# A change to a kernel

A Trainium2 kernel in raw Bass. Each change is traced through the code before it is run; then its result is given, and at the end why.

## The inputs

From the reference program:

~~~python
kernel_name = 'mk_recurrent_d2_jaxref_r8_cf61c7'
~~~

The reference program's inputs, by name, type and shape:

~~~text
L0_attn_x: float32 [1, 1024, 512]
L0_attn_Wqk_w: float32 [128, 512]
L0_attn_Wqk_b: float32 [128]
L0_attn_Wv_w: float32 [64, 512]
L0_attn_Wv_b: float32 [64]
L0_attn_Wo_w: float32 [512, 64]
L0_attn_Wo_b: float32 [512]
L0_ffn_W_base: float32 [512, 512]
L0_ffn_b_base: float32 [512]
L0_ffn_W_router: float32 [8, 512]
L0_ffn_A: float32 [8, 16, 512]
L0_ffn_B: float32 [8, 512, 16]
L1_attn_Wq: float32 [4096, 512]
L1_attn_Wk: float32 [1024, 512]
L1_attn_Wv: float32 [1024, 512]
L1_attn_Wo: float32 [512, 4096]
L1_attn_q_norm_w: float32 [128]
L1_attn_k_norm_w: float32 [128]
L1_ffn_w_up_codes: int32 [704512]
L1_ffn_w_up_absmax: float32 [11008]
L1_ffn_b_up: float32 [1376]
L1_ffn_w_up_lora_a: float32 [512, 16]
L1_ffn_w_up_lora_b: float32 [16, 1376]
L1_ffn_w_down_codes: int32 [704512]
L1_ffn_w_down_absmax: float32 [11008]
L1_ffn_b_down: float32 [512]
L1_ffn_w_down_lora_a: float32 [1376, 16]
L1_ffn_w_down_lora_b: float32 [16, 512]
~~~

## The kernel

This version passes the check below. Parts that the changes do not touch are left out, as marked.

~~~python
import math
import numpy as np
import concourse.bass as bass
from concourse import mybir
from contextlib import ExitStack
F32 = mybir.dt.float32
F32R = mybir.dt.float32r
I32 = mybir.dt.int32
ALU = mybir.AluOpType
ACT = mybir.ActivationFunctionType
AX = mybir.AxisListType
P = 128
TOK, D = 1024, 512
NT, KT = TOK // P, D // P
# ... lines 15 to 18 left out
FT = -(-FF // P)
LN_EPS, RMS_EPS = 1e-5, 1e-6
WQK_H, WQK_L = 0, 2048
WBASE_H, WBASE_L = 4096, 6144
NVAR = 256
WVAR_H, WVAR_L = 8192, 9216
WEXP_H, WEXP_L = 10240, 10752
# ... lines 26 to 28 left out
UNITS, HEADS = 4, 4
NBX = UNITS * NT
# ... lines 31 to 35 left out
PT = 16384
OT = 19456
# ... lines 38 to 43 left out
C_ID = 0
# ... lines 45 to 65 left out
L0_CHUNKS = (_cut(0, WQK_H, WQK_L, 2048, RAWC) + _cut(2048, WVAR_H, WVAR_L, KT * NVAR, 512)
             + _cut(3072, WBASE_H, WBASE_L, 2048, RAWC) + _cut(5120, WEXP_H, WEXP_L, 512, 512)
# ... lines 68 to 72 left out
DELTA_AT = {0: (3,), 1: (4,), 2: (5,), 3: (6,), 4: (7,), 5: (8,), 6: (9, 10)}
QK_FIRST = ((0, 0), (2, 0), (2, 1))
QK_THEN = ((1, 0), (3, 0), (3, 1), (0, 1), (1, 1))
# ... lines 76 to 93 stand in the diff
    return [(kind, s - d) for d, kind in enumerate(("OS", "OH", "WO", "LS", "LA", "XT")) if first <= s - d < last]
# ... lines 95 to 112 stand in the diff
M_END = _k
H_AT = {}
for _i in sorted((i for i in M_AT if i[0] in ("X", "OH", "XT")), key=M_AT.get):
    H_AT[_i] = len(H_AT)
# ... lines 117 to 120 left out
def block_of(n):
    return ORDER[n % NT]
def slot_items(n):
    j = n % NT
    nk = block_of(n) + 1
    s1, s2, kv = n + 1 < STEPS, n + 2 < STEPS, n + NT < STEPS
    seq = []
    def put(*names, when=True):
        if when:
            seq.extend(names)
    def keys(*kbs):
        put(*[("T", kb) for kb in kbs if kb < nk])
    def weights(kind, *ks):
        put(*[("CH", kind, k) for k in ks], when={"K": j == 0 < n and kv, "W": j == 1, "Q": j == 5 and kv}[kind])
# ... lines 135 to 164 left out
    else:
# ... lines 166 to 178 left out
        weights("Q", 0, 1)
# ... lines 180 to 183 left out
        put("WO")
# ... lines 185 to 188 left out
        weights("Q", 2, 3)
# ... lines 190 to 196 left out
    return seq
T_LN0, T_OUT = 0, 24
TAIL_HIGH = {0: ("Q", 0, 2), 1: ("Q", 0, 3)}
TAIL_LOW = {1: ("Q", 0, 2), 2: ("Q", 0, 3)}
KV_STEP = (1, 2, 3, 4, 6, 7, 8, 9)
SC_STEP = (2, 3, 4, 5, 7, 8, 9, 10)
KT_STEP = (3, 4, 5, 6, 8, 9, 10, 11)
# ... lines 204 to 210 stand in the diff
        seq += [(kind, b) for b, step in enumerate(steps) if step == k]
    return seq
TAIL = [x for k in range(TAIL_STEPS) for x in tail_items(k)]
T_AT = {}
for _x in TAIL:
    if _x[0] in ("OS", "OH", "XT", "KT", "KV", "QT"):
        T_AT[_x] = T_OUT + len(T_AT)
# ... lines 218 to 226 stand in the diff
EX_BASE = EX_PRO + 4
C_PRO = {("K", 0, 0): 0, ("K", 0, 1): 1, ("Q", 0, 0): 2, ("Q", 0, 1): 3, ("Q", 0, 2): 4, ("Q", 0, 3): 5,
         ("K", 1, 0): 6, ("K", 1, 1): 7}
def _tables():
    t, s, w, pv = T_BASE, S_BASE, W_BASE, PV_BASE
    c = len(C_PRO)
    sq = 8
    at = {}
    for k in range(4):
        at[-3, ("CH", "Q", k)] = C_PRO["Q", 0, k]
    for k in range(2):
        at[0, ("CH", "K", k)] = C_PRO["K", 1, k]
    for n in range(STEPS):
        for x in slot_items(n):
            if x in ("PKV", "WO", "UP") or x[0] in ("T", "FA"):
# ... lines 242 to 287 left out
def hold(eng, sem, value, passed):
    eng.wait_ge(sem, value)
    if not isinstance(value, int):
        eng.sem_inc(passed, 1)
class Tally:
    def __init__(self, eng, sem, passed):
        self.eng, self.sem, self.passed, self.base, self.n = eng, sem, passed, 0, 0
# ... lines 295 to 297 left out
    def settle(self):
        hold(self.eng, self.sem, self.base + self.n, self.passed)
# ... lines 300 to 305 left out
def program(nc, x, w0, w1, codes, absmax, lora, consts, rows, rel, out):
    with ExitStack() as ctx:
        def sb(name, shape, dt=F32):
            return ctx.enter_context(nc.sbuf_tensor(name, shape, dt))
        def sem(name):
            return ctx.enter_context(nc.semaphore(name))
        x1_dram = nc.dram_tensor("x1_scratch", (TOK, D), F32, kind="Internal").ap()
        wd_dram = nc.dram_tensor("dequantised", (P, FT * 1024), F32, kind="Internal").ap()
        XT = sb("XT", [P, 2, KT, TOK], F32R)
# ... lines 315 to 325 left out
        C = sb("C", [P, NCONST])
# ... lines 327 to 336 left out
        ST = sb("ST", [P, 2, 6])
# ... lines 338 to 343 left out
        MS = sb("MS", [P, 5])
# ... lines 345 to 347 left out
        LA = DQ[:, :, :].rearrange("p a n -> p (a n)")
        HN = LA[:, 0:1024]
# ... lines 350 to 368 left out
        IDENT = C[:, C_ID:C_ID + P]
        S = [ctx.enter_context(nc.psum_tensor(f"S{k}", [P, 1024], F32)) for k in range(2)]
        T = [ctx.enter_context(nc.psum_tensor(f"T{k}", [P, 512], F32)) for k in range(2)]
        VB = ctx.enter_context(nc.psum_tensor("VB", [P, 512], F32))
        WB = ctx.enter_context(nc.psum_tensor("WB", [P, 512], F32))
# ... lines 374 to 388 left out
        m_full = sem("m_full")
        m_free = sem("m_free")
        s_full = sem("s_full")
        s_free = sem("s_free")
        w_full = sem("w_full")
        w_free = sem("w_free")
# ... lines 395 to 404 left out
        hn_ready = sem("hn_ready")
        m_high = sem("m_high")
# ... lines 407 to 451 left out
        p_passed = sem("p_passed")
# ... lines 453 to 481 left out
        def r(off, n, p=P):
            return R[0:p, off:off + n]
        def rf(off, n, p=P):
            return R[0:p, off:off + n].bitcast(F32)
        @block.sync
        def _(sp):
# ... lines 488 to 535 left out
            w1_first("Q", 0, 0)
            w1_first("Q", 0, 1)
            for t in range(EARLY):
                store_x1(t)
            w1_first("Q", 0, 2)
            w1_first("Q", 0, 3)
            sp.wait_ge(pv_done, PV_BASE - 1)
            for t in range(EARLY, NT):
# ... lines 544 to 547 left out
            for t in range(EARLY, NT):
# ... lines 549 to 559 left out
            def load_codes(g, i):
                if isinstance(g, int):
                    cc = (LOOP * g + i) // 4
# ... lines 563 to 569 stand in the diff
                    sp.dma_start(CODES, codes[bass.ds(g * (4 * P) + i // 4 * P, P), :]).then_inc(in_codes, 16)
            def slot(g, i):
                jj = i % 4
# ... lines 573 to 582 left out
                if not isinstance(g, int) or known < STEPS - NT:
                    if j == 2:
                        w1_next("Q", g, i + 3, 0)
                        w1_next("Q", g, i + 3, 1)
                    if j == 5:
                        w1_next("Q", g, i, 2)
                        w1_next("Q", g, i, 3)
# ... lines 590 to 652 left out
        def _(pool):
            e = nc.gpsimd
            ch = Tally(pool, p_chain, p_passed)
            def low_half(q, hi, lo, n, np_=P):
                hold(pool, w_high, q + 1, p_passed)
                e.tensor_tensor(r(lo, n, np_), RAW[0:np_, q % 2, 0:n], rf(hi, n, np_), ALU.subtract).then_inc(split, 1)
# ... lines 659 to 712 left out
            for t in range(NT):
                hn = HN[:, t * P:(t + 1) * P].rearrange("p (n r) -> p n r", r=RANK0)
                weight = RT[:, 7, t * NEXP:(t + 1) * NEXP].unsqueeze(2).to_broadcast([P, NEXP, RANK0])
                e.tensor_tensor(hn, hn, weight, ALU.mult).then_inc(hn_ready, 1)
            def shift0(u):
                hold(pool, max_done, 16 + u, p_passed)
                hold(pool, m_full, M_AT["SH", u - 1] + 1, p_passed)
                rows_ = SHF.rearrange("p (b h n) -> p b h n", b=4, h=HEADS)
                hi = r(PT, 16)
# ... lines 722 to 724 left out
                e.tensor_tensor(rows_[:, :, :, 25], MX[:, :].rearrange("p (b h) -> p b h", b=4), hi, ALU.subtract)\
                    .then_inc(shift_ready, 1)
            def add_bias0(t):
                hold(pool, w_free, W_AT["F", t] + 1, p_passed)
                g = G[:, t * D:(t + 1) * D]
                e.tensor_tensor(g, g, ROWS[:, R_BB:R_BB + D], ALU.add).then_inc(y_ready, 1)
            def gate0(t):
                hold(pool, y_tanh, t + 1, p_passed)
# ... lines 733 to 735 left out
            def w1_low(kind, group, k):
                q = QL1 + C_PRO[kind, group, k]
                hold(pool, w_high, q + 1, p_passed)
                hold(pool, w_full, W_AT["F", NT - 1] + 1, p_passed)
# ... lines 740 to 746 stand in the diff
            for x in range(NBX):
                if x == FILL_X:
# ... lines 749 to 751 left out
                for it in unit_items(x):
                    if it[0] == "MM" and it[2] == PAIRS - 1:
                        shift0(it[1])
                    elif it[0] == "HN":
# ... lines 756 to 758 left out
                    elif it[0] == "WO":
# ... lines 760 to 762 left out
            for k in range(TAIL_STEPS):
                if k in TAIL_LOW:
                    w1_low(*TAIL_LOW[k])
                for kind, t in tail_items(k):
                    if kind == "WO":
# ... lines 768 to 826 left out
        def _(act):
            e = nc.scalar
            act.wait_ge(in_const, 16)
            def high_xt(k, t):
                act.wait_ge(t_full, k + 1)
                e.activation(XT[:, 0, :, t * P:(t + 1) * P], T[k % 2][:, :].rearrange("p (k n) -> p k n", k=KT),
                             ACT.Copy).then_inc(t_act, 1)
            def high_half(q, hi, n, np_=P, count=None):
                act.wait_ge(in_raw[q % 2], 16 * (q // 2 + 1) if count is None else count)
                e.activation(r(hi, n, np_), RAW[0:np_, q % 2, 0:n], ACT.Copy).then_inc(w_high, 1)
# ... lines 837 to 840 left out
            def qk_halves(i, blk, bank):
# ... lines 842 to 845 left out
                e.activation(r(PT + i % 2 * 512, 512), bank[:, :], ACT.Identity, bias=C[:, C_BQK + blk:C_BQK + blk + 1])\
# ... lines 847 to 854 left out
            for t in range(NT):
                k = T_A["VAR", t]
                act.wait_ge(t_full, k + 1)
                e.activation(HN[:, t * P:(t + 1) * P], T[k % 2][:, 64:192], ACT.Copy).then_inc(t_act, 1)
# ... lines 859 to 865 left out
            def exp0(x, p):
                act.wait_ge(st_full, 2 * x + p + 1)
# ... lines 868 to 879 stand in the diff
                    act.wait_ge(gate_done, t - 1)
                e.activation(TMP[t % 2], G[:, t * D:(t + 1) * D], ACT.Tanh, scale=0.5).then_inc(y_tanh, 1)
# ... lines 882 to 888 stand in the diff
                act.wait_ge(in_raw[q % 2], 16 * (q // 2 + 1))
                e.activation(w1_view(kind, k, W_H), raw_view(kind, q), ACT.Copy).then_inc(w_high, 1)
# ... lines 891 to 898 stand in the diff
                        exp0(x, it[1])
                    elif it[0] == "X":
                        high_hn(it[1])
                    elif it[0] == "HN":
# ... lines 903 to 909 stand in the diff
                    elif it[0] == "XT":
                        k, t = M_AT[it], it[1]
                        act.wait_ge(m_full, k + 1)
                        e.activation(XT[:, 0, :, t * P:(t + 1) * P], T[k % 2][:, :].rearrange("p (k n) -> p k n", k=KT),
                                     ACT.Copy).then_inc(m_high, 1)
# ... lines 915 to 918 left out
                if x == FILL_X:
                    tanh0(NT - 1)
            sums0(UNITS - 1)
            def sum_squares(m, wcount, k):
                act.wait_ge(w_full, wcount)
                for a in range(4):
                    e.activation(JUNK[:, m % 2 * 5 + a, :], WB[:, a * HD:(a + 1) * HD], ACT.Square,
                                 accum_out=SQ[:, m % 2, a:a + 1]).then_inc(squares, 1)
                return k
            def squares_k(m, tcount, tk):
                act.wait_ge(t_full, tcount)
                e.activation(JUNK[:, m % 2 * 5 + 4, :], tk[:, 0:HD], ACT.Square, accum_out=SQ[:, m % 2, 4:5]).then_inc(squares, 1)
                e.activation(VS[:, (m - 2) % 4, :], tk[:, HD:2 * HD], ACT.Copy).then_inc(t_act, 1)
            def high_q(m, tq, bq):
                act.wait_ge(t_full, tq)
                e.activation(r(QT + m % 2 * 1024, 512), bq[:, :], ACT.Copy, scale=QKW[:, 0:1]).then_inc(t_act, 1)
            def high_k(group, b, tk, bk):
                act.wait_ge(t_full, tk)
                e.activation(kv(group, b * P, P), bk[:, 0:P], ACT.Copy, scale=QKW[:, 1:2]).then_inc(t_act, 1)
# ... lines 938 to 942 left out
            for s in range(TAIL_STEPS):
                for x in tail_items(s):
# ... lines 945 to 948 left out
                    elif kind == "OH":
                        high_on(b, T_AT[x], t_full, t_act)
# ... lines 951 to 957 stand in the diff
                        e.activation(JUNK[:, b % 2 * 5 + 4, :], T[k % 2][:, 0:HD], ACT.Square,
                                     accum_out=SQK[:, 0, b:b + 1]).then_inc(squares0, 1)
                        e.activation(kv(0, 2 * TOK + b * P, P), T[k % 2][:, HD:2 * HD], ACT.Copy).then_inc(t_act, 1)
# ... lines 961 to 971 left out
            def lines(g, i, part):
                jj = i % 4
                todo = {(1, 0): (0, 1), (1, 1): (2,), (2, 0): (3, 4), (2, 1): (5,), (3, 0): (6,), (3, 1): (7,)}
                for ln in todo.get((jj, part), ()):
                    chunk = g * 4 + i // 4
                    to = {0: 1, 4: 2}.get(ln, 3)
# ... lines 978 to 985 left out
                    e.activation(DQ[:, to, :], CODES, ACT.Copy, scale=sc, bias=bi).then_inc(line, 1)
            def slot(g, i):
# ... lines 988 to 990 left out
                for it in slot_items(known):
                    if it[0] == "T":
# ... lines 993 to 996 left out
                        e.activation(r(PT + AT[i, ("PV", kb)] % 3 * 1024, 512), T[AT[known, it] % 2][:, :],
                                     ACT.Copy).then_inc(t_act, 1)
# ... lines 999 to 1002 left out
                    elif it == "WO":
                        act.wait_ge(t_act, at(g, i, "WO"))
# ... lines 1005 to 1013 left out
                    elif it == "E":
                        act.wait_ge(pv_done, at(g, i, ("PV", block_of(i))) + 1)
                        e.activation(r(OT + i % 2 * 1024, 512), VB[:, :], ACT.Copy).then_inc(ot_high, 1)
                    elif it[0] == "CH":
# ... lines 1018 to 1022 left out
                        elif c == 0:
                            act.wait_ge(t_full, at(g, i - 1, "WO") + 1)
                        act.wait_ge(in_raw[(QL1 + AT[known, it]) % 2], raw_count(g, i, it))
                        e.activation(w1_view(kind, c, W_H), raw_view(kind, QL1 + AT[known, it]), ACT.Copy).then_inc(w_high, 1)
                    elif it[0] == "FA":
# ... lines 1028 to 1030 left out
                        e.activation(r(dst, n, STACK), T[AT[known, it] % 2][0:STACK, 0:n], ACT.Copy).then_inc(t_act, 1)
                    elif it == "FB":
                        act.wait_ge(in_lora, 16 * 12)
                        e.activation(r(BU, FT * P, STACK), RAWF[0:STACK, 0:FT * P], ACT.Copy).then_inc(stack_high, 1)
                        e.activation(r(BD, D, STACK), VSF[0:STACK, :], ACT.Copy).then_inc(stack_high, 1)
# ... lines 1036 to 1043 left out
            def high_tile(j):
                act.wait_ge(delta_added, 2 * max(j, FT - 1 if j == FT - 2 else 0) + 2)
                e.activation(tile(FW_HI[j]), STAGE[j % 4], ACT.Copy).then_inc(fw_high, 1)
# ... lines 1047 to 1076 left out
        def _(dve):
            e = nc.vector
            ch = Tally(dve, v_chain, v_passed)
            def stats(t, src):
                k = t % 2
                ch.link(e.bn_stats(ST[:, k, :], src))
                e.bn_aggr(MV[:, k, :], ST[:, k, :]).then_inc(var_ready, 1)
# ... lines 1084 to 1089 left out
            def low_xt(k, t):
                dve.wait_ge(t_act, k + 1)
                e.tensor_tensor(XT[:, 1, :, t * P:(t + 1) * P], T[k % 2][:, :].rearrange("p (k n) -> p k n", k=KT),
                                XT[:, 0, :, t * P:(t + 1) * P].bitcast(F32), ALU.subtract).then_inc(t_free, 1)
# ... lines 1094 to 1103 left out
            e.tensor_tensor(MS[:, 4:5], lk, MS[:, 0:1], ALU.subtract).then_inc(masks_ready, 1)
# ... lines 1105 to 1126 left out
            def join_parts(i, blk, nt):
                dve.wait_ge(qk_part, i + 1)
                high = MS[:, 1:2] if blk < 2 else MS[:, 3:4]
# ... lines 1130 to 1142 left out
            def max0(x):
                dve.wait_ge(s_full, x + 1)
                e.tensor_reduce(MX[:, x:x + 1], S[x % 2][:, :], AX.X, ALU.max, negate=True).then_inc(max_done, 1)
# ... lines 1146 to 1163 left out
            e.tensor_tensor(by_e(1), by_e(0), over_e(RT[:, 3, 0:NT]), ALU.subtract).then_inc(row_ready, 1)
# ... lines 1165 to 1202 left out
            hi = r(PT + 1024, 16)
# ... lines 1204 to 1206 left out
            e.tensor_tensor(rows_[:, :, :, 25], MX[:, :].rearrange("p (b h) -> p b h", b=4), hi, ALU.subtract)\
                .then_inc(shift_ready, 1)
            qk(7, *QK_THEN[4])
            def max1(u, j):
                qb, c, heads = pair_rows(j)
                for i in range(2):
                    k, x = M_AT["MM", u, j] + i, qb * HEADS + heads[i]
                    dve.wait_ge(m_full, k + 1)
                    e.tensor_reduce(MH[:, u % 2, c, x:x + 1], T[k % 2][:, :], AX.X, ALU.max, negate=True)\
                        .then_inc(m_free, 1)
            def join_halves(u):
                dve.wait_ge(m_free, M_AT["MM", u, PAIRS - 1] + 2)
                dve.wait_ge(shift_ready, u)
                e.tensor_tensor(MX[:, :], MH[:, u % 2, 0, :], MH[:, u % 2, 1, :], ALU.min).then_inc(max_done, 1)
            def add_shift(u):
                k = M_AT["SH", u]
# ... lines 1223 to 1232 stand in the diff
                sums = T[k % 2][:, 0:256].rearrange("p (h e) -> p h e", h=H0)
                ch.link(e.reciprocal(RS[:, t % 2, :], sums[:, :, E0]))
                on = ON[:, t % 2, :].rearrange("p (h c e) -> p h c e", c=2, h=H0)
                if t in (2, 3):
                    dve.wait_ge(m_full, M_AT["OH", t - 2] + 1)
# ... lines 1238 to 1241 left out
                                       ALU.mult, ALU.mult).then_inc(on_ready, 1)
                e.scalar_tensor_tensor(on[:, :, 1, :], sums[:, :, 0:E0], -1.0 / math.sqrt(H0 * E0), inv,
# ... lines 1244 to 1256 stand in the diff
                dve.wait_ge(x1_ready, t + 1)
                if t >= 2:
                    dve.wait_ge(xn_ready, NT + t - 1)
                stats(NT + t, X1[t])
            def apply_x1(t):
                if t in (2, 3):
                    dve.wait_ge(m_full, M_AT["XT", t - 2] + 1)
                elif t == 4:
# ... lines 1265 to 1272 stand in the diff
                        max1(it[1], it[2])
                        if it[2] == PAIRS - 1:
# ... lines 1275 to 1277 left out
                    elif it[0] == "X":
                        low_hn(it[1])
                    elif it[0] == "OS":
                        normalise(it[1], M_AT[it], m_full, m_free)
                    elif it[0] == "OH":
                        dve.wait_ge(m_high, H_AT[it] + 1)
                        low_on(it[1], M_AT[it], m_free)
                    elif it[0] == "WO":
# ... lines 1286 to 1290 left out
                    elif it[0] == "XT":
                        k, t = M_AT[it], it[1]
                        dve.wait_ge(m_high, H_AT[it] + 1)
                        e.tensor_tensor(XT[:, 1, :, t * P:(t + 1) * P], T[k % 2][:, :].rearrange("p (k n) -> p k n", k=KT),
                                        XT[:, 0, :, t * P:(t + 1) * P].bitcast(F32), ALU.subtract).then_inc(m_free, 1)
# ... lines 1296 to 1299 left out
            def scale_qk(m, icount, tcopy):
# ... lines 1301 to 1305 left out
                q.then_inc(w_free, 1)
# ... lines 1307 to 1315 left out
            def low_k(group, b, tk, bk):
                dve.wait_ge(t_act, tk)
                e.scalar_tensor_tensor(kv(group, TOK + b * P, P), bk[:, 0:P], QKW[:, 1:2], kvf(group, b * P, P),
                                       ALU.mult, ALU.subtract).then_inc(t_free, 1)
            def bias_max(m, a, L, scount, bank):
                hold(dve, s_full, scount, v_passed)
# ... lines 1322 to 1325 left out
            def low_pt(k, c, bank, kc):
                dve.wait_ge(t_act, k)
                o = PT + kc % 3 * 1024
                e.tensor_tensor(r(o + 512, 512), bank[:, :], rf(o, 512), ALU.subtract).then_inc(t_free, 1)
            def copies0(b):
# ... lines 1331 to 1335 left out
                e.tensor_tensor(kv(0, 3 * TOK + b * P, P), T[k % 2][:, HD:2 * HD], kvf(0, 2 * TOK + b * P, P),
                                ALU.subtract).then_inc(t_free, 1)
# ... lines 1338 to 1340 left out
                e.tensor_scalar(KN[b % 2], KN[b % 2], SQK[:, 2, b:b + 1], None, ALU.mult).then_inc(k0_ready, 1)
            def scale_q0(m):
# ... lines 1343 to 1349 stand in the diff
                if kind == "OS":
                    dve.wait_ge(t_act, T_AT[x] + 1)
# ... lines 1352 to 1355 left out
                elif kind == "WO":
# ... lines 1357 to 1361 left out
                elif kind == "XT":
# ... lines 1363 to 1400 left out
            def slot(g, i):
# ... lines 1402 to 1404 left out
                for it in slot_items(known):
# ... lines 1406 to 1416 left out
                    elif it == "WO":
                        dve.wait_ge(t_full, at(g, i, "WO") + 1)
                        t = block_of(i - 1)
                        dve.wait_ge(t_free, at(g, i, "WO"))
# ... lines 1421 to 1425 left out
                    elif it == "PKV":
                        first = known == 0 and isinstance(g, int)
                        copy_k(at(g, i, "PKV") + 1, T[AT[known, "PKV"] % 2], T_BASE if first else at(g, i - 1, "KT") + 1)
                    elif it == "QN":
                        if known + NT < STEPS:
                            scale_qk(i + 2, n0 + 3, at(g, i, "PKV") + 1)
                        else:
                            dve.wait_ge(t_full, at(g, i - 1, "QT") + 1)
                            scale_qk(i + 2, n0 + 3, None)
                            dve.wait_ge(w_free, at(g, i, "PQ") + 1)
# ... lines 1436 to 1440 left out
                    elif it == "E":
                        o = OT + i % 2 * 1024
                        dve.wait_ge(ot_high, n0 + 1 + OT_BASE)
                        e.tensor_tensor(r(o + 512, 512), VB[:, :], rf(o, 512), ALU.subtract).then_inc(ot_low, 1)
                    elif it[0] == "CH":
                        kind, c = it[1], it[2]
                        dve.wait_ge(w_high, at(g, i, it) + (QL1 + 1))
                        e.tensor_tensor(w1_view(kind, c, W_L), raw_view(kind, QL1 + AT[known, it]),
                                        w1_view(kind, c, W_H).bitcast(F32), ALU.subtract).then_inc(split, 1)
                    elif it[0] == "FA":
# ... lines 1451 to 1453 left out
                        e.tensor_tensor(R[64:STACK, dst:dst + n], T[k % 2][64:STACK, 0:n],
                                        R[64:STACK, dst:dst + n].bitcast(F32), ALU.subtract).then_inc(t_free, 1)
                    elif it == "FB":
                        dve.wait_ge(stack_high, 2)
                        e.tensor_tensor(R[32:64, BU:BU + FT * P], RAWF[32:64, 0:FT * P],
                                        R[32:64, BU:BU + FT * P].bitcast(F32), ALU.subtract).then_inc(stack_low, 1)
                        e.tensor_tensor(R[32:64, BD:BD + D], VSF[32:64, :], R[32:64, BD:BD + D].bitcast(F32),
                                        ALU.subtract).then_inc(stack_low, 1)
# ... lines 1462 to 1476 left out
            def split_up(u):
# ... lines 1478 to 1485 left out
                e.tensor_tensor(r(o + 512, 512), src, rf(o, 512), ALU.subtract).then_inc(t_free, 1)
# ... lines 1487 to 1520 left out
        def _(pe):
            e = nc.tensor
            def mm3(dst, lh, ll, rh, rl, start, stop):
                e.matmul(dst, lh, rh, start=start, stop=False)
                e.matmul(dst, lh, rl, start=False, stop=False)
                return e.matmul(dst, ll, rh, start=False, stop=stop)
            def xt(half, kt, a, n):
                return XT[:, half, kt, a:a + n]
# ... lines 1529 to 1543 left out
            def qk(blk, nt):
                k = T_A["QK", blk, nt]
                ring(k)
                for kt in range(KT):
                    c = kt * 512 + blk * P
                    last = mm3(T[k % 2][:, :], r(WQK_H + c, P), r(WQK_L + c, P), xt(0, kt, nt * 512, 512),
                               xt(1, kt, nt * 512, 512), kt == 0, kt == KT - 1)
                last.then_inc(t_full, 1)
            def var(t):
                k = T_A["VAR", t]
                ring(k)
                for kt in range(KT):
                    c = kt * NVAR
                    last = mm3(T[k % 2][:, 0:NVAR], xt(0, kt, t * P, P), xt(1, kt, t * P, P), r(WVAR_H + c, NVAR),
                               r(WVAR_L + c, NVAR), kt == 0, kt == KT - 1)
# ... lines 1559 to 1570 left out
                last.then_inc(s_full, 1)
            def base(t, kt):
                if kt == 0 and t:
# ... lines 1574 to 1579 stand in the diff
            qk(*QK_FIRST[1])
            qk(*QK_FIRST[2])
            pe.wait_ge(split, W0_VAR)
# ... lines 1583 to 1604 left out
            for kt in range(KT):
                base(0, kt)
            def mring(k):
                if k >= 2:
                    pe.wait_ge(m_free, k - 1)
                else:
                    pe.wait_ge(t_free, T_OUT - 1 + k)
            def turn_shift(u):
# ... lines 1613 to 1617 left out
                last.then_inc(m_full, 1)
            def max1(u, j):
                k = M_AT["MM", u, j]
                qb, c, heads = pair_rows(j)
                pe.wait_ge(m_free, k)
                if k == 1:
                    pe.wait_ge(t_free, T_OUT)
                for i in range(2):
                    b, blk, tok = rows0(u, heads[i])
                    qc, kc = QS + blk + tok + qb * P, KS + blk + c * 512
                    e.matmul(T[(k + i) % 2][:, :], R[b, qc:qc + P], R[b, kc:kc + 512], start=True, stop=True)\
                        .then_inc(m_full, 1)
            def keys0(x, p):
                u, kb = x // NT, x % NT
                if kb == 0 and p == 0:
                    pe.wait_ge(m_free, M_AT["SH", u] + 1)
# ... lines 1634 to 1643 left out
            def values0(x):
                u, kb = x // NT, x % NT
                pe.wait_ge(st_exp, 2 * x + 2)
                if u and kb == 0:
                    pe.wait_ge(sums_ready, u)
                for h in range(HEADS):
# ... lines 1650 to 1665 stand in the diff
                    last = e.transpose(T[k % 2][:, hg * P:(hg + 1) * P],
                                       SUMS[t // 4 * 2 + hg][:, t % 4 * P:(t % 4 + 1) * P], IDENT)
                last.then_inc(full, 1)
            def turn_on(t, k, full):
# ... lines 1670 to 1688 stand in the diff
                        keys0(x, it[1])
                    elif it[0] == "MM":
                        max1(it[1], it[2])
                    elif it[0] == "PV":
                        values0(it[1])
                    elif it[0] == "SH":
                        turn_shift(it[1])
# ... lines 1696 to 1702 stand in the diff
                        mring(M_AT[it])
                        turn_sums(it[1], M_AT[it], m_full)
                    elif it[0] == "OH":
                        mring(M_AT[it])
                        pe.wait_ge(m_free, M_AT["OS", it[1]] + 1)
                        turn_on(it[1], M_AT[it], m_full)
                    elif it[0] == "WO":
                        output0(it[1], m_free, M_AT["OH", it[1]] + 1)
                    elif it[0] == "XT":
                        mring(M_AT[it])
                        turn_x(M_AT[it], X1N[it[1]], NT + it[1] + 1, m_full)
            values0(NBX - 1)
            def ring0(k):
                if k >= T_OUT + 2:
                    pe.wait_ge(t_free, k - 1)
                else:
                    pe.wait_ge(m_free, M_END)
            def project_q(row, wait_w, chunk):
                pe.wait_ge(w_free, wait_w)
                for kt in range(KT):
                    pe.wait_ge(split, chunk(kt) + (QL1 + 1))
                    c = kt * 768
                    last = mm3(WB[:, :], xt(0, kt, row * P, P), xt(1, kt, row * P, P), r(W_H + c, 512),
                               r(W_L + c, 512), kt == 0, kt == KT - 1)
                last.then_inc(w_full, 1)
            def project_kv(row, k, bank, chunk):
                ring(k)
                pe.wait_ge(split, chunk + (QL1 + 1))
                for kt in range(KT):
                    c = kt * 768 + 512
                    last = mm3(bank[:, 0:256], xt(0, kt, row * P, P), xt(1, kt, row * P, P), r(W_H + c, 256),
                               r(W_L + c, 256), kt == 0, kt == KT - 1)
                last.then_inc(t_full, 1)
            def transpose_q(k, bank):
                ring(k)
                for a in range(4):
                    last = e.transpose(bank[:, a * P:(a + 1) * P], QN[:, a * HD:(a + 1) * HD], IDENT)
                last.then_inc(t_full, 1)
            def transpose_k(k, bank, src):
                ring(k)
                e.transpose(bank[:, 0:P], src, IDENT).then_inc(t_full, 1)
            def scores1(m, a, L, wait_s, wait_t, bank):
# ... lines 1745 to 1749 left out
                for c in range(0, L, 512):
                    w = min(512, L - c)
                    last = mm3(bank[:, c:c + w], r(q, P), r(q + 512, P), kv(m // NT, c, w), kv(m // NT, TOK + c, w),
                               True, True)
                last.then_inc(s_full, 1)
# ... lines 1755 to 1761 stand in the diff
                    k = T_AT[x]
                    if kind in ("OS", "OH", "XT"):
                        ring0(k)
                    if kind == "OS":
                        turn_sums(b, k, t_full)
                    elif kind == "OH":
                        pe.wait_ge(t_free, T_AT["OS", b] + 1)
                        turn_on(b, k, t_full)
# ... lines 1770 to 1776 stand in the diff
                        project_kv(b, k, T[k % 2], C_PRO["K", 0, 1])
                    elif kind == "KT":
                        pe.wait_ge(k0_ready, b + 1)
# ... lines 1780 to 1783 left out
            for a in range(4):
                if a < 2:
                    pe.wait_ge(st_exp, 2 * NBX)
                scores1(0, a, P, a - 1 if a >= 2 else None, T_BASE, S[a % 2])
            def values1(g, i, kb):
# ... lines 1789 to 1794 left out
                o = PT + AT[i, ("PV", kb)] % 3 * 1024
                v = 2 * TOK + kb * P
                mm3(VB[:, :], kv(i // NT, v, P), kv(i // NT, v + TOK, P), r(o, 512), r(o + 512, 512),
                    kb == 0, kb == block_of(i)).then_inc(pv_done, 1)
# ... lines 1799 to 1808 left out
            def slot(g, i):
# ... lines 1810 to 1812 left out
                for it in slot_items(known):
# ... lines 1814 to 1848 left out
                    elif it[0] == "FA":
# ... lines 1850 to 1853 left out
                        first, n = (0, KT) if x == 0 else (KT + (x - 1) * 4, min(4, FT - (x - 1) * 4))
# ... lines 1855 to 1869 left out
            def delta_up(j):
                if j == 0:
                    pe.wait_ge(w_free, W_END)
# ... lines 1873 to 1996 left out
~~~

## The check

Each version is built for the chip and then run in the instruction-level simulator with its race detector on. The run must end, and the outputs must be finite and agree with the reference within bounds. A version can fail by a data race, a semaphore race, a deadlock, NaN or inf, wrong values, a read of memory that it has not written, or a refusal by the build. The simulator fills memory that was never written with NaN and refuses most reads of bytes that still belong to an earlier tile.

## Change 1, to the kernel above

~~~diff
--- before.py
+++ after.py
@@ -76,18 +76,26 @@
 T_A = {}
 for _x in ([("QK",) + x for x in QK_FIRST] + [("VAR", t) for t in range(NT)] + [("QK",) + x for x in QK_THEN]):
     T_A[_x] = NT + len(T_A)
-W_AT = {("F", t): t for t in range(NT)}
-FILL = [("X", 0), ("HN", 0)]
+EARLY = 4
+W_AT = {}
+for _x in ([("F", t) for t in range(NT)] + [("WO", t) for t in range(NT)] + [("PQ", 0), ("PQ", 1)]):
+    W_AT[_x] = len(W_AT)
+FILL_X = 22
+FILL = {0: [("HN", 0)]}
 for _t in range(1, NT):
-    FILL += [("B", _t, 0), ("B", _t, 1), ("X", _t), ("B", _t, 2), ("B", _t, 3), ("HN", _t)]
-FILL_X = 24
+    _b = [("B", _t, m) for m in range(3 * KT)]
+    FILL.update({3 * _t - 2: _b[:5], 3 * _t - 1: _b[5:10], 3 * _t: _b[10:] + [("HN", _t)]})
 PAIRS = 16
-PAIRS_PRE = 2
-def pair(n):
-    return ("MM", 1 + n // PAIRS, n % PAIRS)
+def couples(x):
+    if x <= 6:
+        u, even, odd = 1, {0: 0, 1: 1}.get(x, x + 1), {0: 0}.get(x, x if x < 3 else x + 1)
+    else:
+        u, even, odd = x // NT + 1 + (x % NT == 7), (x + 1) % NT, (x + 1) % NT
+    extra = {1: ("MM", 1, 4), 2: ("MM", 1, 5)}.get(x)
+    return ("MM", u, 2 * even), ("MM", u, 2 * odd + 1), extra
 def pair_rows(j):
     return j // 4, j // 2 % 2, (2, 3) if j % 2 == 0 else (0, 1)
-EARLY, EARLY_X = 4, 24
+EARLY_X = 23
 HIGH_AT = {22: ("K", 0, 0), 23: ("K", 0, 1), 28: ("Q", 0, 0), 29: ("Q", 0, 1)}
 LOW_AT = {24: ("K", 0, 0), 25: ("K", 0, 1), 29: ("Q", 0, 0), 30: ("Q", 0, 1)}
 def token_items(s, first, last):
@@ -95,18 +103,21 @@
 def head_items(s):
     return token_items(s, 0, EARLY) if s >= 0 else []
 def unit_items(x):
-    maxima = [[pair(2 * x + PAIRS_PRE + i)] if 2 * x + PAIRS_PRE + i < 3 * PAIRS else [] for i in range(2)]
-    a, b = (min(n, FILL_X) * len(FILL) // FILL_X for n in (x, x + 1))
-    fill = FILL[a:b] + head_items(x - EARLY_X)
-    seq = [("ST", 0)] + maxima[0]
-    if x:
-        seq.append(("PV", x - 1))
+    fill = FILL.get(x, []) + head_items(x - EARLY_X)
+    first, second, extra = couples(x) if x < 23 else (None, None, None)
+    if x == 0:
+        return [("ST", 0), ("ST", 1), first] + fill + [second]
+    seq = [("ST", 0)] + ([first] if first else []) + [("PV", x - 1)]
+    if x == 1:
+        seq.append(("X", 1))
     if x in (7, 15, 23):
         seq.append(("SH", x // NT + 1))
-    return seq + [("ST", 1)] + maxima[1] + fill
+    cut_ = 2 if second else 0
+    return seq + fill[:cut_] + [("ST", 1)] + ([second] if second else []) + fill[cut_:] + ([extra] if extra else [])
 M_AT = {("SH", 0): 0}
+PRELUDE = [("X", 0)]
 _k = 1
-for _i in [pair(n) for n in range(PAIRS_PRE)] + [i for x in range(NBX) for i in unit_items(x)]:
+for _i in PRELUDE + [i for x in range(NBX) for i in unit_items(x)]:
     if _i[0] in ("MM", "SH", "X", "OS", "OH", "XT"):
         M_AT[_i] = _k
         _k += 2 if _i[0] == "MM" else 1
@@ -204,7 +215,7 @@
 PQ_STEP, SQ_STEP, QT_STEP = (5, 9), (6, 10), (7, 11)
 TAIL_STEPS = 12
 def tail_items(k):
-    seq = [("XT", EARLY - 1)] if k == 0 else []
+    seq = []
     seq += token_items(EARLY + k, EARLY, NT)
     for kind, steps in (("SC", SC_STEP), ("KT", KT_STEP), ("KV", KV_STEP), ("PQ", PQ_STEP), ("SQ", SQ_STEP),
                         ("QT", QT_STEP)):
@@ -218,9 +229,7 @@
 T_BASE = T_OUT + len(T_AT)
 S_PRO = 16
 S_BASE = S_PRO + 4
-W_OUT = NT
-W_PRO = W_OUT + NT
-W_BASE = W_PRO + 2
+W_BASE = len(W_AT)
 PV_BASE = UNITS * NT
 OT_BASE = 0
 EX_PRO = 0
@@ -563,7 +572,7 @@
                     if cc:
                         sp.wait_ge(dq_selected, cc)
                     else:
-                        sp.wait_ge(w_free, W_OUT + NT)
+                        sp.wait_ge(w_free, W_AT["WO", NT - 1] + 1)
                     sp.dma_start(CODES, codes[cc * P:(cc + 1) * P, :]).then_inc(in_codes, 16)
                 else:
                     sp.wait_ge(dq_selected, g * 4 + i // 4)
@@ -740,7 +749,7 @@
                 e.tensor_tensor(w1_view(kind, k, W_L), raw_view(kind, q), w1_view(kind, k, W_H).bitcast(F32),
                                 ALU.subtract).then_inc(split, 1)
             def add_x(t):
-                hold(pool, w_free, W_OUT + t + 1, p_passed)
+                hold(pool, w_free, W_AT["WO", t] + 1, p_passed)
                 hold(pool, in_x[t % 4], 16 * (t // 4 + 3), p_passed)
                 e.tensor_tensor(X1[t], X1[t], G[:, t * D:(t + 1) * D], ALU.add).then_inc(x1_ready, 1)
             pool.wait_ge(in_rows, 16)
@@ -868,12 +877,10 @@
                 if x >= 2 and p == 0:
                     act.wait_ge(pv_done, x - 1)
                 e.activation(PT0[x % 2][:, p * 1024:(p + 1) * 1024], S[p][:, :], ACT.Exp).then_inc(st_exp, 1)
-            def high_hn(t):
-                k = M_AT["X", t]
+            def high_hn(g):
+                k = M_AT["X", g]
                 act.wait_ge(m_full, k + 1)
-                if t >= 2:
-                    act.wait_ge(w_full, W_AT["F", t - 2] + 1)
-                e.activation(r(OT + t % 2 * 256, P), T[k % 2][:, 0:P], ACT.Copy).then_inc(m_high, 1)
+                e.activation(r(OT + g * 1024, 512), T[k % 2][:, :], ACT.Copy).then_inc(m_high, 1)
             def tanh0(t):
                 act.wait_ge(y_ready, t + 1)
                 if t >= 2:
@@ -882,7 +889,7 @@
             def sums0(u):
                 act.wait_ge(pv_done, (u + 1) * NT)
                 if u == 3:
-                    act.wait_ge(m_full, M_AT["X", NT - 1] + 1)
+                    act.wait_ge(m_full, M_AT["X", 1] + 1)
                 e.activation(SUMS[u], VB[:, :], ACT.Copy).then_inc(sums_ready, 1)
             def w1_high(kind, group, k):
                 q = QL1 + C_PRO[kind, group, k]
@@ -891,8 +898,9 @@
             def high_on(t, k, full, high):
                 act.wait_ge(full, k + 1)
                 if t >= 2:
-                    act.wait_ge(w_full, W_OUT + t - 1)
-                e.activation(r(OT + 512 + t % 2 * 256, P), T[k % 2][:, 0:P], ACT.Copy).then_inc(high, 1)
+                    act.wait_ge(w_full, W_AT["WO", t - 2] + 1)
+                e.activation(r(PT + 1024 + t % 2 * 256, P), T[k % 2][:, 0:P], ACT.Copy).then_inc(high, 1)
+            high_hn(0)
             for x in range(NBX):
                 for it in unit_items(x):
                     if it[0] == "ST":
@@ -903,7 +911,7 @@
                         t = it[1]
                         act.wait_ge(w_full, W_AT["F", t] + 1)
                         e.activation(G[:, t * D:(t + 1) * D], WB[:, :], ACT.Copy).then_inc(w_free, 1)
-                    elif it[0] == "B" and it[2] == 2:
+                    elif it[0] == "B" and it[2] == 4:
                         tanh0(it[1] - 1)
                     elif it[0] == "OH":
                         high_on(it[1], M_AT[it], m_full, m_high)
@@ -951,7 +959,7 @@
                     elif kind == "XT":
                         high_xt(T_AT[x], b)
                     elif kind == "PQ":
-                        sum_squares(b, W_PRO + b + 1, None)
+                        sum_squares(b, W_AT[x] + 1, None)
                     elif kind == "KV":
                         k = T_AT[x]
                         act.wait_ge(t_full, k + 1)
@@ -1223,10 +1231,10 @@
                 dve.wait_ge(m_full, k + 1)
                 q = QS + u % 2 * 1024 + u // 2 * 512
                 e.tensor_tensor(r(q, 512), T[k % 2][:, :], rf(q, 512), ALU.add).then_inc(m_free, 1)
-            def low_hn(t):
-                k, o = M_AT["X", t], OT + t % 2 * 256
-                dve.wait_ge(m_high, H_AT["X", t] + 1)
-                e.tensor_tensor(r(o + P, P), T[k % 2][:, 0:P], rf(o, P), ALU.subtract).then_inc(m_free, 1)
+            def low_hn(g):
+                k, o = M_AT["X", g], OT + g * 1024
+                dve.wait_ge(m_high, H_AT["X", g] + 1)
+                e.tensor_tensor(r(o + 512, 512), T[k % 2][:, :], rf(o, 512), ALU.subtract).then_inc(m_free, 1)
             ch.settle()
             def normalise(t, k, full, free):
                 dve.wait_ge(full, k + 1)
@@ -1244,13 +1252,13 @@
                                        ALU.mult, ALU.mult).then_inc(free, 1)
             def low_on(t, k, free):
                 if t >= 2:
-                    dve.wait_ge(w_full, W_OUT + t - 1)
-                o = OT + 512 + t % 2 * 256
+                    dve.wait_ge(w_full, W_AT["WO", t - 2] + 1)
+                o = PT + 1024 + t % 2 * 256
                 e.scalar_tensor_tensor(r(o + P, P), rf(o, P), C[:, C_MASK + 3:C_MASK + 4], T[k % 2][:, 0:P],
                                        ALU.mult, ALU.subtract).then_inc(free, 1)
             def gated_output(t):
                 dve.wait_ge(gate_done, t + 1)
-                dve.wait_ge(w_full, W_OUT + t + 1)
+                dve.wait_ge(w_full, W_AT["WO", t] + 1)
                 g = G[:, t * D:(t + 1) * D]
                 e.scalar_tensor_tensor(g, WB[:, :], 0.5, g, ALU.mult, ALU.mult).then_inc(w_free, 1)
             def stats_x1(t):
@@ -1265,8 +1273,7 @@
                     dve.wait_ge(pv_done, PV_BASE)
                 apply(NT + t, X1[t], X1N[t])
             add_shift(0)
-            for n in range(PAIRS_PRE):
-                max1(*pair(n)[1:])
+            low_hn(0)
             for x in range(NBX):
                 for it in unit_items(x):
                     if it[0] == "MM":
@@ -1343,7 +1350,7 @@
                 if m:
                     dve.wait_ge(t_full, T_AT["QT", m - 1] + 1)
                 scale_qk(m, m + 1, None)
-                dve.wait_ge(w_free, W_PRO + m + 1)
+                dve.wait_ge(w_free, W_AT["PQ", m] + 1)
                 dve.sem_inc(qk_ready, 1)
             for x in TAIL:
                 kind, t = x
@@ -1574,6 +1581,12 @@
                     pe.wait_ge(w_free, W_AT["F", t])
                 c = kt * 512
                 mm3(WB[:, :], xt(0, kt, t * P, P), xt(1, kt, t * P, P), r(WBASE_H + c, D), r(WBASE_L + c, D), kt == 0, False)
+            def base_part(t, m):
+                if m == 0:
+                    pe.wait_ge(w_free, W_AT["F", t])
+                kt, c = m // 3, m // 3 * 512
+                e.matmul(WB[:, :], xt(m % 3 // 2, kt, t * P, P), r((WBASE_H, WBASE_L, WBASE_H)[m % 3] + c, D),
+                         start=m == 0, stop=False)
             pe.wait_ge(split, W0_QK)
             pe.wait_ge(t_free, NT)
             qk(*QK_FIRST[0])
@@ -1650,16 +1663,18 @@
                     last = e.matmul(VB[h * 32:(h + 1) * 32, :], VF[:, kb, u % 2 * HEADS + h, :],
                                     PT0[x % 2][:, h * D:(h + 1) * D], start=kb == 0, stop=kb == NT - 1)
                 last.then_inc(pv_done, 1)
-            def turn_hn(t):
-                k = M_AT["X", t]
+            def turn_hn(g):
+                k = M_AT["X", g]
                 mring(k)
-                pe.wait_ge(hn_ready, t + 1)
-                e.transpose(T[k % 2][:, 0:P], HN[:, t * P:(t + 1) * P], IDENT).then_inc(m_full, 1)
+                pe.wait_ge(hn_ready, 4 * g + 4)
+                for t in range(4):
+                    last = e.transpose(T[k % 2][:, t * P:(t + 1) * P], HN[:, (4 * g + t) * P:(4 * g + t + 1) * P], IDENT)
+                last.then_inc(m_full, 1)
             def experts(t):
-                pe.wait_ge(m_free, M_AT["X", t] + 1)
+                pe.wait_ge(m_free, M_AT["X", t // 4] + 1)
                 pe.wait_ge(split, W0_EXP)
-                o = OT + t % 2 * 256
-                mm3(WB[:, :], r(o, P), r(o + P, P), r(WEXP_H, D), r(WEXP_L, D), False, True).then_inc(w_full, 1)
+                o = OT + t // 4 * 1024 + t % 4 * P
+                mm3(WB[:, :], r(o, P), r(o + 512, P), r(WEXP_H, D), r(WEXP_L, D), False, True).then_inc(w_full, 1)
             def turn_sums(t, k, full):
                 pe.wait_ge(sums_ready, t // 4 * 2 + 2)
                 for hg in range(2):
@@ -1670,19 +1685,18 @@
                 pe.wait_ge(on_ready, t + 1)
                 e.transpose(T[k % 2][:, 0:P], ON[:, t % 2, :], IDENT).then_inc(full, 1)
             def output0(t, low, count):
-                pe.wait_ge(w_free, W_OUT + t)
+                pe.wait_ge(w_free, W_AT["WO", t])
                 if t == 0:
                     pe.wait_ge(ones_set, 1)
                     pe.wait_ge(in_rows, 16)
                     pe.wait_ge(split, W0_O)
                 e.matmul(WB[:, :], ONES, ROWS[0:1, R_BO:R_BO + D], start=True, stop=False)
                 pe.wait_ge(low, count)
-                o = OT + 512 + t % 2 * 256 + P
+                o = PT + 1024 + t % 2 * 256 + P
                 e.matmul(WB[:, :], r(o, P), r(WO0_H, D), start=False, stop=False)
                 e.matmul(WB[:, :], r(o, P), r(WO0_L, D), start=False, stop=True).then_inc(w_full, 1)
             turn_shift(0)
-            for n in range(PAIRS_PRE):
-                max1(*pair(n)[1:])
+            turn_hn(0)
             for x in range(NBX):
                 for it in unit_items(x):
                     if it[0] == "ST":
@@ -1696,7 +1710,7 @@
                     elif it[0] == "X":
                         turn_hn(it[1])
                     elif it[0] == "B":
-                        base(it[1], it[2])
+                        base_part(it[1], it[2])
                     elif it[0] == "HN":
                         experts(it[1])
                     elif it[0] == "OS":
@@ -1755,7 +1769,7 @@
             for x in TAIL:
                 kind, b = x
                 if kind == "PQ":
-                    project_q(block_of(b), W_PRO + b, lambda kt: C_PRO["Q", 0, kt])
+                    project_q(block_of(b), W_AT[x], lambda kt: C_PRO["Q", 0, kt])
                 elif kind == "WO":
                     output0(b, t_free, T_AT["OH", b] + 1)
                 elif kind in ("OS", "OH", "XT", "KV", "KT", "QT"):
@@ -1770,7 +1784,7 @@
                     elif kind == "XT":
                         turn_x(k, X1N[b], NT + b + 1, t_full)
                     elif kind == "KV":
-                        if b < EARLY - 1:
+                        if b < EARLY:
                             pe.wait_ge(m_free, M_AT["XT", b] + 1)
                         else:
                             pe.wait_ge(t_free, T_AT["XT", b] + 1)
~~~

### Trace

1. Hunks in order.
 - Constants: `EARLY` moves. `W_AT` gains WO and PQ entries. `FILL` becomes a dictionary over units. `couples(x)` replaces `pair(n)`. `EARLY_X` goes from 24 to 23.
 - `unit_items` emits first, second and extra maxima. `PRELUDE` places `("X", 0)` in the m ring, which alternates T[0] and T[1].
 - `tail_items` loses its leading XT. `W_BASE` becomes `len(W_AT)`.
 - sync and Pool: `w_free` counts through `W_AT`.
 - ACT: `high_hn(g)` writes 512 columns at OT + g*1024. `high_on` writes at PT + 1024. The SUMS[3] wait moves to X 1. tanh moves to part 4. The PQ count goes through `W_AT`.
 - DVE: `low_hn(g)`, `low_on`, `gated_output`, the prelude and the QN count.
 - PE: `base_part`, four transposes in `turn_hn`, new offsets in `experts`, `output0`, the prelude, `project_q` and the KV wait.

2. `W_AT` values: F takes 0 to 7, WO 8 to 15, PQ 16 and 17, and the length is 18. The old numbers were W_OUT = 8, W_PRO = 16 and W_BASE = 18. `W_AT["WO", t - 2] + 1` = t + 7 equals the old `W_OUT + t - 1`. The renaming keeps every value.

3. Does `base_part` give the same products as `mm3`? m%3 = 0 is half 0 with H, 1 is half 0 (1//2 = 0) with L, and 2 is half 1 with H. kt = m//3 and c = kt*512. Only m = 0 has start set, and m = 11 is the last, kt = 3. These are the same twelve matmuls. For t = 1, `FILL[1]`, `FILL[2]` and `FILL[3]` hold parts 0–4, 5–9 and 10–11 plus HN 1. For t = 7 the units are 19, 20 and 21. The set is complete.

4. Prelude slots. SH 0 has k = 0 and X 0 has k = 1, on T[1]. PE `mring(1)` waits for t_free ≥ 24, so T[1] is free. `turn_hn(0)` waits for hn_ready ≥ 4. The four transposes write 512 fp32 columns, exactly one bank. ACT waits for m_full ≥ 2, then raises m_high to 1. DVE `low_hn(0)` waits for m_high ≥ `H_AT["X", 0] + 1` = 1, then m_free reaches 2. `experts(0)` waits for m_free ≥ 2. The operand offset `t // 4 * 1024 + t % 4 * P` with the low half 512 higher matches the writer's layout. This handshake is sound.

5. Do the maxima from `couples` cover every j from 0 to 15 for each u? For x ≥ 7: x = 7 gives u = 0+1+1 = 2 with j 0, 1. x = 8 gives u = 2 with j 2, 3. x = 14 gives j 14, 15. x = 15 gives u = 3 with j 0, 1, and x = 22 gives u = 3 with j 14, 15. Units 2 and 3 are complete.

6. For u = 1, by hand:
 - x = 0: even 0, odd 0, so j 0 and 1.
 - x = 1: even 1 gives j 2, odd 1 gives j 3, extra j 4.
 - x = 2: even = x + 1 = 3 gives j 6. odd = `x if x < 3` = 2 gives j 5. The extra, `2: ("MM", 1, 5)`, is j 5 again.
 - x = 3: even 4, odd 4, so j 8 and 9.
 - x = 4, 5, 6: j 10 to 15.
 So j = 5 appears twice and j = 7 never.

7. What does the duplicate do to the ring numbers? The loop sets `M_AT[_i] = _k` and then adds 2, so a second visit overwrites the first.
 - SH 0: 0. X 0: 1.
 - x = 0: MM(1,0) 2, MM(1,1) 4.
 - x = 1 is ST, MM(1,2) 6, PV, X 1 at 8, MM(1,3) 9, extra MM(1,4) 11.
 - x = 2: MM(1,6) 13, MM(1,5) 15, fill parts (no m slot), extra MM(1,5) overwrites with 17. The next number is 19.
 `M_AT["MM", 1, 5]` is therefore 17 at both places.

8. Running PE at the first MM(1,5) in x = 2: `pe.wait_ge(m_free, k)` with k = 17. The slots consumed so far are 0 to 14, so at most 15 increments of m_free can have come. The two missing ones would have to come from DVE's own next ring item.

9. DVE at the same item: `k, x = M_AT["MM", u, j] + i, ...` and `dve.wait_ge(m_full, k + 1)`, so m_full ≥ 18 for i = 0. PE has raised m_full through slots 0 to 14, which is 15, and raises no more until it passes its wait. Could another engine raise either one? The printed m_free increments are all on DVE (`add_shift`, `low_hn`, max1, `low_on`, XT and `normalise`), in ring order. The printed m_full increments are all on PE. ACT and Pool only wait on m_full here. PE waits for 17 with 15 available, and DVE waits for 18 with 15 available. Neither can move.

10. Does anything stop earlier, at x = 0 or 1? MM(1,0) waits for m_free ≥ 2, reached by SH and X 0. MM(1,1) waits for 4, reached. X 1 at k = 8 uses T[0]: `mring(8)` waits for m_free ≥ 7, the free of slot 6, and hn_ready ≥ 8 is met by Pool's eight multiplies. MM(1,3) at 9 waits for 9, so X 1 must be freed. ACT reaches `high_hn(1)` after exp of part 0 and PE's earlier work, and none of that depends on MM(1,3). ACT's `tanh0(0)` in x = 1 needs y_ready 1, which Pool gives after the F 0 copy. No stop appears before x = 2.

11. Could a race come first? X 0 writes OT to OT + 1023 and X 1 writes OT + 1024 to OT + 2047, disjoint and after PT's 3072 columns. Both precede the later OT use. The PT + 1024 region of `high_on` is first touched from x ≥ 24, which the run never reaches. SUMS[3] is guarded by the X 1 wait. Other uses of these columns early on lie in lines left out.

12. Remaining places: head tokens 0 to 3 begin at x = 23, and XT 3 falls at s = 8, x = 31, inside the loop. That agrees with dropping the tail's XT and with `b < EARLY` waiting on m_free. These are consistent but unreached.

13. Weighing: the absent MM(1,7) would leave maxima unwritten that `join_halves` reads, but the stop at the first MM(1,5) is certain on every schedule and comes before it. The forecast is a hang, with PE waiting for m_free 17 and DVE waiting for m_full 18.

Verdict before the run: it deadlocks (chance of passing: 2 in 100).

### Result

The version deadlocked.

~~~text
DeadlockException: Deadlock detected!
simulate(): machine quiescent with 57 timeline(s) still parked — deadlock:
  core 0 I-2557: parked on SemWait { wait: SyncWait { sync_type: semaphore, id: 149, ant_name: Some("st_full"), wait_mode: sem_ge_imm, wait_value: Some(7), wait_reg: None }, receive_overhead_ns: 4 }
  core 0 I-527: parked on SemWait { wait: SyncWait { sync_type: semaphore, id: 136, ant_name: Some("w_free"), wait_mode: sem_ge_imm, wait_value: Some(2), wait_reg: None }, receive_overhead_ns: 35 }
  core 0 I-5991: parked on SemWait { wait: SyncWait { sync_type: semaphore, id: 131, ant_name: Some("m_full"), wait_mode: sem_ge_imm, wait_value: Some(18), wait_reg: None }, receive_overhead_ns: 7 }
[cut]
~~~

## Trying a fix

Steps 6 to 9 found it: `m_full` at 18 is DVE's wait at the first MM(1,5). PE's `m_free` wait for 17 is not visible before the cut. The second entry of `extra` repeats j 5; it must name the missing j 7. No other printed couple repeats.

~~~diff
--- before.py
+++ after.py
@@ -92,5 +92,5 @@
     else:
         u, even, odd = x // NT + 1 + (x % NT == 7), (x + 1) % NT, (x + 1) % NT
-    extra = {1: ("MM", 1, 4), 2: ("MM", 1, 5)}.get(x)
+    extra = {1: ("MM", 1, 4), 2: ("MM", 1, 7)}.get(x)
     return ("MM", u, 2 * even), ("MM", u, 2 * odd + 1), extra
 def pair_rows(j):
~~~

Unit 1 now visits each j from 0 to 15 once. MM(1,5) keeps slot 15 and MM(1,7) takes 17, so every wait matches the slots consumed, the total stays, and all of MH is written. The risk is a second fault in what the hang hid: `high_on` at PT + 1024, the head tokens from x = 23, or a left-out line tied to the old order. The printed waits there look consistent. Chance of passing: 90 in 100.

The patched version passed the check.

The run confirms that the changed entry ends the deadlock and that the new unit order agrees with the reference, head and tail included; it was not run on a chip. The patch cures the fault: pair 7 gets its maximum back, no wait is added, and nothing of the change is given up. It does not test each hunk alone, and the printed `couples` needs no second mend.

## Why change 1 failed

Each item of the ring needs one slot number of its own, equal to the count of slots used before it. The rule comes from the code: PE and DVE use that number as a count to wait for. Before the change the numbering met `pair(n)` once for each n, so no key could come twice. The waits are unsatisfiable on a chip too, a usual cause of a hang by the Trainium skill's page "Debugging Trainium Hangs".

The trace in hindsight. The forecast was right. Steps 6 and 7 decided it, by running `couples` for unit 1 and noticing that the second visit overwrites the slot number. Steps 8 and 9 turned that into two waits above the count available. The parked `st_full` wait belongs to `exp0(3, 0)`, which agrees with step 10: units 0 and 1 do not stop the run.

Step 11 left the early use of the OT and PT columns open where lines are left out, and step 12 judged the head and tail items from printed code only. The deadlock does not test the head and tail items. The patched version, which differs in one entry, closes both for the simulator. Step 11 is false where it says that the region at PT + 1024 is first touched from x ≥ 24: DVE's printed `hi = r(PT + 1024, 16)` is an operand of a subtraction before the unit loop. The missing pair of step 13 is part of the same slip, and the patched version restores it.

To carry over. When a hand-written schedule table replaces a formula and a dictionary numbers its items, enumerate the irregular entries and check that each item appears exactly once. A repeated key overwrites its slot number, and the first visit then waits for counts that only its own slots or later ones can supply.
